# A change to a kernel

A Trainium2 kernel in raw Bass. Each change is traced through the code before it is run; then its result is given, and at the end why.

## The inputs

The reference program's inputs, by name, type and shape:

~~~text
x: float32 [8, 256, 288]
cond_1152: float32 [8, 288]
L0_cond_qkv_w: float32 [288, 864]
L0_cond_qkv_b: float32 [864]
L0_cond_proj_w: float32 [288, 288]
L0_cond_proj_b: float32 [288]
L0_cond_fc1_w: float32 [288, 1152]
L0_cond_fc1_b: float32 [1152]
L0_cond_fc2_w: float32 [1152, 288]
L0_cond_fc2_b: float32 [288]
L0_cond_ada_w: float32 [288, 1728]
L0_cond_ada_b: float32 [1728]
L1_cond_g1: float32 [1]
L1_cond_g2: float32 [1]
L1_cond_qkv_w: float32 [864, 288]
L1_cond_qkv_b: float32 [864]
L1_cond_qg: float32 [1]
L1_cond_kg: float32 [1]
L1_cond_proj_w: float32 [288, 288]
L1_cond_proj_b: float32 [288]
L1_cond_fc1_w: float32 [1152, 288]
L1_cond_fc1_b: float32 [1152]
L1_cond_fc2_w: float32 [288, 1152]
L1_cond_fc2_b: float32 [288]
L1_cond_ada_w: float32 [1728, 288]
L1_cond_ada_b: float32 [1728]
~~~

## The kernel

This version passes the check below. Parts that the changes do not touch are left out, as marked.

~~~python
from contextlib import ExitStack
import numpy as np
import concourse.bass as bass
from concourse import mybir
F32 = mybir.dt.float32
F32R = mybir.dt.float32r
U32 = mybir.dt.uint32
I32 = mybir.dt.int32
ALU = mybir.AluOpType
ACT = mybir.ActivationFunctionType
AX = mybir.AxisListType
P = 128
NB = 8
NU = 2 * NB
TOK = 256
NT = TOK // P
D = 288
H = 16
DH = D // H
# ... lines 20 to 22 left out
GH, NG = 4, 4
# ... lines 24 to 28 left out
BLK = BH * DH
QKW = 2 * D
KDATA = 3 * DH
KMAX = KDATA + 8
KSUM = KMAX + 1
# ... lines 34 to 42 left out
M0, M1, S0, S1, V0, V1, W0, W1 = range(8)
PASSES = ((0, 0, P), (1, 1, P), (0, 3, P), (1, 4, P), (3, 0, P), (4, 1, P), (2, 2, KREM))
COL_BLOCKS = ((0, BLK), (BLK, 2 * BLK), (2 * BLK, 3 * BLK), (3 * BLK, 4 * BLK), (4 * BLK, QKW))
def wait(eng, sem, value):
    if value > 0:
        eng.wait_ge(sem, value)
def is_unit(u):
    return 0 <= u < NU
def layer_of(u):
    return u // NB
# ... lines 53 to 63 left out
    rows = [(3, 0, 0, 0, 4, 0, DH), (3, 72, 1, 0, 3, 0, DH), (3, 126, 1, 3, 1, 0, 2),
            (4, 0, 1, 3, 1, 2, 16), (4, 16, 2, 0, 4, 0, DH), (4, 88, 3, 0, 2, 0, DH), (4, 124, 3, 2, 1, 0, 4)]
# ... lines 66 to 74 left out
def build(nc, A, out):
    with ExitStack() as ctx:
        sb = lambda name, shape, dt=F32: ctx.enter_context(nc.sbuf_tensor(name, shape, dt))
        sem = lambda name: ctx.enter_context(nc.semaphore(name))
# ... lines 79 to 107 left out
        stack = sb("stack", [P, 2, 2, H // 2 * TOK], F32R)
# ... lines 109 to 116 left out
        nm = sb("nm", [2 * H, TOK], F32R)
# ... lines 118 to 122 left out
        with ExitStack() as at:
            sw = lambda name, shape, dt=F32R: at.enter_context(nc.sbuf_tensor(name, shape, dt))
            wqkv = sw("wqkv", [P, 5, 3 * D])
            wproj = sw("wproj", [P, 5, D])
# ... lines 127 to 131 left out
        with ExitStack() as at:
            sw = lambda name, shape: at.enter_context(nc.sbuf_tensor(name, shape, F32))
# ... lines 134 to 137 left out
        with ExitStack() as at:
            sw = lambda name, shape: at.enter_context(nc.sbuf_tensor(name, shape, F32))
# ... lines 140 to 149 left out
        ps = ctx.enter_context(nc.psum_tensor("ps", [P, 8, 512], F32))
        x_mid = nc.dram_tensor("x_mid", (NB, TOK, D), F32, kind="Internal").ap()
# ... lines 152 to 162 left out
        wt_done, wr_done = sem("wt_done"), sem("wr_done")
        xp_in, xr_in = sem("xp_in"), [sem("xr_in0"), sem("xr_in1")]
        gate_a_in, gate_m_in = sem("gate_a_in"), sem("gate_m_in")
        stack_in, nm_in, v_in = ([sem(f"{s}{p}") for p in range(2)] for s in ("stack_in", "nm_in", "v_in"))
        v_out, stored = sem("v_out"), sem("stored")
        bn_done, aggr_done, var_done, rstd_done = (sem(s) for s in ("bn_done", "aggr_done", "var_done", "rstd_done"))
        z_done, zt_ps, y_done, hi_done, rem_done, lo_done = (
            sem(s) for s in ("z_done", "zt_ps", "y_done", "hi_done", "rem_done", "lo_done"))
        qk_ps, qkr_ps, qkh_done, qkl_done = (sem(s) for s in ("qk_ps", "qkr_ps", "qkh_done", "qkl_done"))
# ... lines 172 to 174 left out
        ordq_done, ordk_done, wide_done = sem("ordq_done"), sem("ordk_done"), sem("wide_done")
        mx_ps, mx_done, nt_ps, nm_done = (sem(s) for s in ("mx_ps", "mx_done", "nt_ps", "nm_done"))
        sc_ps, exp_done, av_ps, osb_done = (sem(s) for s in ("sc_ps", "exp_done", "av_ps", "osb_done"))
        ot_ps, rcp_done, orow_done, or_ps, ohi_done, olo_done = (
            sem(s) for s in ("ot_ps", "rcp_done", "orow_done", "or_ps", "ohi_done", "olo_done"))
        pj_ps, gated_done, x_att = (sem(s) for s in ("pj_ps", "gated_done", "x_att"))
        f1_ps, gelu_done, ghi_done, glo_done = (sem(s) for s in ("f1_ps", "gelu_done", "ghi_done", "glo_done"))
        f2_ps, f2g_done, x_mlp = (sem(s) for s in ("f2_ps", "f2g_done", "x_mlp"))
        def q_of(u, phase):
            return NORM_AT[("attention", "mlp")[phase], u]
# ... lines 185 to 190 left out
        def _(sp):
# ... lines 192 to 206 left out
            def load_wqkv(layer):
                for blk, slot in ((0, 3), (1, 4), (2, 2)):
                    to, w = wqkv_raw[:, slot, :], A[f"wqkv{layer}"][:, blk, :]
# ... lines 210 to 213 left out
            def load_wproj(layer):
                w = A[f"wproj{layer}"]
                heads = w.rearrange("(j e) g n -> g j e n", j=GH)
                for slot, row, g, j, nj, d, nd in PROJ_ROWS:
                    src = heads[g, j:j + nj, d:d + nd, :] if nj > 1 else heads[g, j, d:d + nd, :]
                    sp.dma_start(wproj_raw[row:row + nj * nd, slot, :], src).then_inc(wp_in, 16)
                for row in (3 * REM, 3 * REM + 1):
                    sp.dma_start(wproj_raw[row:row + 1, 2, :], w[DH:DH + 1, 0, :]).then_inc(wp_in, 16)
# ... lines 222 to 224 left out
            def load_xp(u):
                b = u % NB
                if u > 0:
                    sp.wait_ge(z_done, 4 * q_of(u - 1, 0) + 4)
                for half in range(NT):
                    if layer_of(u) == 0:
                        src = A["x"][b, P * half:P * half + P, :].rearrange("(j r) d -> r j d", r=H)
                    else:
                        sp.wait_ge(stored, 16 * (b + 1))
                        src = x_mid[b, P * half:P * half + P, :]
                    sp.dma_start(xp[:, half, :], src).then_inc(xp_in, 16)
            def load_xr(u):
# ... lines 237 to 239 left out
                src = A["x"] if layer_of(u) == 0 else x_mid
                sp.dma_start(xr[:, u % 2, :, :], src[b].rearrange("(t p) d -> p t d", p=P)).then_inc(xr_in[u % 2], 16)
            def load_gate_a(u):
                wait(sp, gated_done, 2 * u)
                sp.dma_start(gate_a[:, :], gates_dram[layer_of(u), u % NB, 0, :].partition_broadcast(P)).then_inc(gate_a_in, 16)
            def load_gate_m(u):
                wait(sp, f2g_done, 2 * u)
# ... lines 247 to 251 left out
            def store_gates(layer):
                sp.wait_ge(rows_set, 2 * layer + 2)
                wait(sp, tanh_done, layer)
                sp.dma_start(gates_dram[layer].rearrange("b g d -> b (g d)"), ada_rows[layer]).then_inc(gates_out, 16)
            def stack_rows(u, side):
                par = u % 2 if layer_of(u) == 1 else 0
                if u <= NB:
                    wait(sp, ordq_done, 2 * u)
                    wait(sp, ordk_done, 2 * u)
# ... lines 261 to 263 left out
                for half in range(2):
                    for part, tile in enumerate((qk_h, qk_h, qk_l) if side == 0 else (qk_h, qk_l, qk_h)):
                        if tile is qk_l:
                            sp.wait_ge(qkl_done, 3 * u + 1 + side)
                        rows = slice(64 * half + DH * part, 64 * half + DH * part + DH)
                        cols = tile[0:BLK, 2 * TOK * side:2 * TOK * (side + 1)]
                        if layer_of(u) == 0:
                            to = stack[rows, par, side, 0:14 * P].rearrange("d (h a t) -> d h a t", h=7, a=2)
                            src = cols.rearrange("r (a f t) -> r a f t", a=2, f=2)[:, :, half, :]
                        else:
                            to = stack[rows, par, side, 0:7 * TOK].rearrange("d (h t) -> d h t", h=7)
                            src = cols[:, half * TOK:(half + 1) * TOK]
                        sp.dma_start(to.bitcast(F32), src.bitcast(F32)).then_inc(stacked(u)[0], 16)
            def stack_tail(u):
                par = u % 2 if layer_of(u) == 1 else 0
                sp.wait_ge(qkh_done, 3 * u + 3)
                sp.wait_ge(qkl_done, 3 * u + 3)
                for side in range(2):
                    for half in range(2):
                        for part, tile in enumerate((qk_h, qk_h, qk_l) if side == 0 else (qk_h, qk_l, qk_h)):
                            rows = slice(64 * half + DH * part, 64 * half + DH * part + DH)
                            if layer_of(u) == 0:
                                to = stack[rows, par, side, 14 * P:16 * P].rearrange("d (h t) -> d h t", h=2)
                                src = tile[2 * DH * side:2 * DH * (side + 1), 4 * TOK + half * P:4 * TOK + (half + 1) * P]
                            else:
                                to = stack[rows, par, side, 7 * TOK:8 * TOK]
                                src = tile[2 * DH * side + half:2 * DH * (side + 1):2, 4 * TOK:5 * TOK]
                            sp.dma_start(to.bitcast(F32), src.bitcast(F32)).then_inc(stacked(u)[0], 16)
            def clear_pattern(u):
# ... lines 293 to 296 left out
                for half in range(2):
                    sp.dma_start(stack[64 * half + KDATA:64 * half + KMAX, u % 2, 1, :].rearrange("p (h t) -> p h t", t=P).bitcast(F32),
                                 apart_r[:, 2, :].unsqueeze(1).to_broadcast([8, H, P]).bitcast(F32)).then_inc(zero_in[u % 2], 16)
            def v_to_groups(u):
                par = u % 2
                sp.wait_ge(v_done, 2 * u + 2)
                wait(sp, v_in[par], 16 * (u // 2))
                for half in range(2):
                    sp.dma_start(v_dram[par].rearrange("(j f r) d -> f r j d", f=2, r=H)[half], v_row[:, half, :]).then_inc(v_out, 16)
                sp.wait_ge(v_out, 32 * u + 32)
                wait(sp, av_ps, 4 * (u - 1))
                sp.dma_start(v_sb[:, par, :, 0:DH],
                             v_dram[par].rearrange("(j g) (h d) -> h j g d", j=8, h=H)).then_inc(v_in[par], 16)
# ... lines 310 to 319 left out
            for half in range(2):
                for side in range(2):
                    sp.dma_start(stack[64 * half + KDATA:64 * half + KMAX, 0, side, :].rearrange("p (h t) -> p h t", t=P).bitcast(F32),
                                 apart_r[:, side, :].unsqueeze(1).to_broadcast([8, H, P]).bitcast(F32)).then_inc(fill_in, 16)
                sp.dma_start(stack[64 * half + KMAX:64 * half + KSUM, 0, 1, :].rearrange("p (h t) -> p h t", t=P).bitcast(F32),
                             ones_r[0:1, :].unsqueeze(1).to_broadcast([1, H, P]).bitcast(F32)).then_inc(fill_in, 16)
            def step(n):
# ... lines 327 to 333 left out
                if O == 7:
                    sp.wait_ge(pj_ps, 2 * NB)
# ... lines 336 to 377 left out
        def _(pool):
            def norm_scale(u, phase):
                q = q_of(u, phase)
                k = phase
# ... lines 382 to 393 left out
            def h_lo(u, phase):
                q = q_of(u, phase)
                pool.wait_ge(hi_done, q + 1)
                pool.tensor_tensor(hs[:, phase, 3:5, :], y[:, 0:2, :], hs[:, phase, 0:2, :].bitcast(F32),
                                   ALU.subtract).then_inc(lo_done, 1)
            def add_attention(u, t):
                pool.wait_ge(gated_done, 2 * u + t + 1)
# ... lines 401 to 410 left out
            def qk_norm(u, t):
                m = u - NB
                pool.wait_ge(rs_chain, 12 * m + 12)
                main = qk_row[:, t, 0:4 * BLK].rearrange("p (b d h) -> p b d h", b=4, d=DH)
                scale = rs[:, t, 0:28].rearrange("p (b h) -> p b h", b=4)
                pool.tensor_tensor(main, main, scale.unsqueeze(2).to_broadcast([P, 4, DH, 7]), ALU.mult)
                rest = qk_row[:, t, 4 * BLK:QKW].rearrange("p (s d i) -> p s d i", s=2, d=DH)
                scale = rs[:, t, 28:32].rearrange("p (s i) -> p s i", s=2)
                pool.tensor_tensor(rest, rest, scale.unsqueeze(2).to_broadcast([P, 2, DH, 2]), ALU.mult).then_inc(norm_done, 1)
# ... lines 420 to 424 left out
            def w2_low(layer, c):
                m = slice(3 * c, 3 * c + 3)
                pool.wait_ge(w2_hi, 3 * layer + c + 1)
                pool.tensor_tensor(w2[:, 1, m, :], w2_raw[:, 1, m, :], w2[:, 0, m, :].bitcast(F32), ALU.subtract).then_inc(w2_lo, 1)
            def step(n):
# ... lines 430 to 442 left out
                if R == 8:
                    blocks_low(wqkv_raw, wqkv, 1, wq_hi, wq_lo)
                if O == 7:
                    blocks_low(wproj_raw, wproj, 1, wp_hi, wp_lo)
                if O == 8:
                    blocks_low(w1_raw, w1, 1, w1_hi, w1_lo)
                if is_unit(G):
                    add_mlp(G, 1)
                if is_unit(O):
# ... lines 452 to 464 stand in the diff
                    blocks_low(w1_raw, w1, 0, w1_hi, w1_lo)
                if n == 0:
                    for c in range(3):
                        w2_low(0, c)
            pool.memset(floor[:, :], EPS0)
            pool.memset(neg_half[:, :], -0.5).then_inc(pool_set, 1)
            pool.wait_ge(pool_set, 1)
            pool.memset(stack[:, 0, :, :].rearrange("p a t -> p (a t)").bitcast(F32), 0.0)
            pool.memset(v_sb[:, :, :, DH + 1:32].rearrange("p a t e -> p (a t) e"), 0.0)
            pool.memset(v_sb[:, :, :, DH:DH + 1].rearrange("p a t e -> p (a t) e"), 1.0).then_inc(set_up, 1)
            blocks_low(wqkv_raw, wqkv, 0, wq_hi, wq_lo)
# ... lines 476 to 478 left out
        def _(act):
            def blocks_high(raw, w, layer, w_in, dmas, hi, tmp, width):
# ... lines 481 to 483 left out
                for c in range(0, width, QKW):
                    end = min(c + QKW, width)
                    wait(act, wr_done, tmp)
                    act.activation(sq[0:KREM, 0:end - c].bitcast(F32R), raw[0:KREM, 2, c:end], ACT.Copy).then_inc(wt_done, 1)
                    tmp += 1
            def w2_high(layer):
                act.wait_ge(w2_in, 48 * (layer + 1))
                for c in range(3):
                    m = slice(3 * c, 3 * c + 3)
                    act.activation(w2[:, 0, m, :], w2_raw[:, 1, m, :], ACT.Copy).then_inc(w2_hi, 1)
            def modulate(u, phase):
                q = q_of(u, phase)
                wait(act, rem_done, q)
                wait(act, lo_done, q)
                act.wait_ge(mod_set, (1 if phase == 0 else 2) if layer_of(u) == 0 else 3)
                for blk in range(3):
                    rows = P if blk < 2 else 3 * REM
                    act.wait_ge(zt_ps, 2 * q + (1 if blk < 2 else 2))
                    src = ps[0:rows, M0, blk * TOK:(blk + 1) * TOK] if blk < 2 else ps[0:rows, M1, 0:TOK]
                    b = u % NB
                    act.activation(y[0:rows, blk, :], src, ACT.Identity, bias=mod[0:rows, layer_of(u), 2 * phase, blk, b:b + 1],
                                   scale=mod[0:rows, layer_of(u), 2 * phase + 1, blk, b:b + 1]).then_inc(y_done, 1)
            def qk_high(u, part):
# ... lines 507 to 512 left out
                rows, cols = (BLK, 2 * TOK) if part < 2 else (4 * DH, TOK)
                bank = (S0, S1, S0)[part] if layer_of(u) == 0 else W1
                act.activation(qk_h[0:rows, 2 * TOK * part:2 * TOK * part + cols], ps[0:rows, bank, 0:cols], ACT.Copy,
                               scale=qk_gain[0:rows, layer_of(u), part:part + 1]).then_inc(qkh_done, 1)
            def row_out(u, i):
                m = u - NB
                act.wait_ge(qkr_ps, 4 * m + i + 1)
                if i == 0:
                    wait(act, ht_ps, 3 * m)
                    act.wait_ge(v_out, 32 * NB)
                act.activation(qk_row[:, i // 2, (i % 2) * D:(i % 2 + 1) * D], ps[:, (S0, S1)[i % 2], 0:D], ACT.Copy).then_inc(row_done, 1)
            def squares(u, t):
                m = u - NB
                act.wait_ge(row_done, 4 * m + 2 * t + 2)
                wait(act, ss_done, 2 * m + t)
                if t == 0 and u in (NB, NB + 2, NB + 3):
                    act.wait_ge(wr_done, {NB: 7, NB + 2: 8, NB + 3: 10}[u])
                act.activation(sq[:, :], qk_row[:, t, :], ACT.Square).then_inc(sq_done, 1)
            def values_out(u, t):
                act.wait_ge(v_ps, 2 * u + t + 1)
                if layer_of(u) == 0:
                    wait(act, v_out, 32 * u)
                    act.activation(v_row[:, t, :], ps[:, (V0, V1)[t], 0:D], ACT.Copy).then_inc(v_done, 1)
                else:
                    wait(act, av_ps, 4 * (u - 1))
                    act.activation(v_sb[:, u % 2, t * H:(t + 1) * H, 0:DH],
                                   ps[:, (V0, V1)[t], 0:D].rearrange("p (h d) -> p h d", h=H), ACT.Copy).then_inc(v_done, 1)
            def exps(u, e):
                i = n_half(u) + e
                act.wait_ge(sc_ps, i + 1)
                if layer_of(u) == 0:
                    wait(act, av_ps, 4 * (u - 1) + e // 2 + 1)
# ... lines 545 to 550 left out
                act.activation(prob[:, i % RING, :], ps[:, (S0, S1)[e % 2], :], ACT.Exp).then_inc(exp_done, 1)
            def o_copy(u, g):
                act.wait_ge(av_ps, 4 * u + g + 1)
                wait(act, ot_ps, 2 * u)
                act.activation(o_sb[:, g, :], ps[:, (V0, V1)[g % 2], (g // 2) * TOK:(g // 2 + 1) * TOK], ACT.Copy).then_inc(osb_done, 1)
            def o_high(u):
                act.wait_ge(or_ps, 2 * u + 1)
                wait(act, f1_ps, NM * u)
                act.activation(hs[:, 1, 0:2, :].rearrange("p a t -> p (a t)"), ps[:, M0, :], ACT.Copy).then_inc(ohi_done, 1)
                act.wait_ge(or_ps, 2 * u + 2)
                act.activation(hs[0:3 * REM, 1, 2, :], ps[0:3 * REM, M1, 0:TOK], ACT.Copy).then_inc(ohi_done, 1)
            def gelu(u, m):
                act.wait_ge(f1_ps, NM * u + m + 1)
                if m % 3 == 0:
                    wait(act, glo_done, 3 * u + m // 3 - 1)
                func = ACT.Gelu if layer_of(u) == 0 else ACT.Gelu_apprx_tanh
                act.activation(g_y[:, (u + m // 3) % 2, m % 3, :], ps[:, (W0, W1)[m % 2], 0:TOK], func).then_inc(gelu_done, 1)
            def g_high(u, j):
                act.wait_ge(gelu_done, NM * u + 3 * j + 3)
                wait(act, f2_ps, 2 * u)
# ... lines 571 to 588 stand in the diff
                    act.wait_ge(fill_in, 16 * 6)
                    wait(act, sc_ps, n_half(u))
                groups = slice(8 * part, 8 * part + 8)
                act.activation(stack[:, 1, 0, :].rearrange("p (r h j) -> p r h j", r=H, h=H)[:, groups, :, :],
                               stack[:, 0, 0, :].rearrange("p (h r j) -> p r h j", r=H, h=H)[:, groups, :, :].bitcast(F32),
                               ACT.Copy).then_inc(ordq_done, 1)
            def step(n):
# ... lines 596 to 631 left out
                if R == 8:
                    blocks_high(wqkv_raw, wqkv, 1, wq_in, WQ_DMAS, wq_hi, 5, 3 * D)
                if O == 7:
                    act.wait_ge(ss_done, 2 * (R - NB))
                    blocks_high(wproj_raw, wproj, 1, wp_in, WP_DMAS, wp_hi, 7, D)
# ... lines 637 to 653 left out
                for i in range(pieces):
# ... lines 655 to 660 left out
                        if i in (1, 3, 4):
                            qk_high(R, (1, 3, 4).index(i))
                        elif i >= 5:
                            values_out(R, i - 5)
                    else:
                        if i < 4:
# ... lines 667 to 674 stand in the diff
                if is_unit(O):
                    g_high(O, 2)
                if G == 7:
                    w2_high(1)
                if n == -2:
                    act.wait_ge(b2_chain, 2)
                    blocks_high(wproj_raw, wproj, 0, wp_in, WP_DMAS, wp_hi, 2, D)
# ... lines 682 to 689 left out
            blocks_high(wqkv_raw, wqkv, 0, wq_in, WQ_DMAS, wq_hi, 0, 3 * D)
# ... lines 691 to 693 left out
        def _(dve):
# ... lines 695 to 701 left out
            def conditions(layer, part):
                dve.wait_ge(ada_ps, 1 if (layer, part) == (0, 0) else 3 * layer + 3)
                for phase in ((0,) if layer == 0 and part == 0 else (1,) if layer == 0 else (0, 1)):
                    if layer == 1 and part == 1:
                        break
                    src = ps[:, W0, 6 * NB * phase:6 * NB * (phase + 1)].rearrange("p (k c b) -> p k c b", k=2, c=3)
                    shift, scale = mod[:, layer, 2 * phase, :, :], mod[:, layer, 2 * phase + 1, :, :]
                    dve.tensor_copy(shift[:, 0:2, :], src[:, 0, 0:2, :])
                    for r in range(3):
                        rows = slice(REM * r, REM * r + REM)
                        dve.tensor_copy(shift[rows, 2, :], src[0:REM, 0, 2, :])
                    for rows, of, blks in [(slice(0, P), slice(0, P), slice(0, 2))] + [
                            (slice(REM * r, REM * r + REM), slice(0, REM), slice(2, 3)) for r in range(3)]:
                        if layer == 0:
                            last = dve.tensor_scalar(scale[rows, blks, :], src[of, 1, blks, :], 1.0, None, ALU.add)
                        else:
                            last = dve.tensor_scalar(scale[rows, blks, :], src[of, 1, blks, :], 1.0, gains[of, phase:phase + 1],
# ... lines 719 to 721 left out
            def gate_rows(layer):
                dve.wait_ge(ada_ps, 3 * layer + 3)
                for i in range(2):
                    src = ps[0:NB, W0, 96:96 + D] if i == 0 else ps[0:NB, W1, 0:D]
                    dve.tensor_copy(ada_rows[layer][:, i * D:(i + 1) * D], src).then_inc(rows_set, 1)
            def stats(u, phase):
                q = q_of(u, phase)
                for t in range(NT):
                    if phase == 0:
                        if t == 0:
                            dve.wait_ge(xp_in, 32 * (u + 1))
                        src = xp[:, t, :]
                    else:
                        dve.wait_ge(x_att, 2 * u + t + 1)
                        src = xr[:, u % 2, t, :]
                    dve.bn_stats(bn[:, phase, t, :], src).then_inc(bn_done, 1)
                for t in range(NT):
                    dve.wait_ge(bn_done, 2 * q + t + 1)
                    dve.bn_aggr(mv[:, phase, t, :], bn[:, phase, t, :]).then_inc(aggr_done, 1)
            def normalize(u, phase):
                q = q_of(u, phase)
                dve.wait_ge(rstd_done, q + 1)
                wait(dve, zt_ps, 2 * q)
                for t in range(NT):
                    src = xp[:, t, :] if phase == 0 else xr[:, u % 2, t, :]
                    rest = z[:, t, 2 * P:ZW].rearrange("p (a r) -> p a r", a=3)
                    wide = src[:, 2 * P:D].unsqueeze(1).to_broadcast([P, 3, REM])
                    for to, x_in in ((z[:, t, 0:2 * P], src[:, 0:2 * P]), (rest, wide)):
                        if layer_of(u) == 0:
                            ins = dve.tensor_scalar(to, x_in, mv[:, phase, t, 0:1], rstd[:, phase, t:t + 1],
                                                    ALU.subtract, ALU.mult)
                        else:
                            ins = dve.tensor_scalar(to, x_in, rstd[:, phase, t:t + 1], None, ALU.mult)
                        ins.then_inc(z_done, 1)
            def h_hi(u, phase):
                q = q_of(u, phase)
                dve.wait_ge(y_done, 3 * q + 3)
                if phase == 0:
                    wait(dve, v_ps, 2 * u)
                else:
                    dve.wait_ge(pj_ps, 2 * u + 2)
                dve.tensor_copy(hs[:, phase, 0:3, :], y[:, :, :]).then_inc(hi_done, 1)
                dve.wait_ge(hi_done, q + 1)
                low = slice(2 * REM, 3 * REM)
                dve.tensor_tensor(hs[low, phase, 2, :], y[low, 2, :], hs[low, phase, 2, :].bitcast(F32),
                                  ALU.subtract).then_inc(rem_done, 1)
            def qk_low(u, part):
                dve.wait_ge(qkh_done, 3 * u + part + 1)
                rows, cols = (BLK, 2 * TOK) if part < 2 else (4 * DH, TOK)
                bank = (S0, S1, S0)[part] if layer_of(u) == 0 else W1
                at = slice(2 * TOK * part, 2 * TOK * part + cols)
                dve.scalar_tensor_tensor(out=qk_l[0:rows, at], in0=ps[0:rows, bank, 0:cols],
                                         scalar=qk_gain[0:rows, layer_of(u), part:part + 1], in1=qk_h[0:rows, at].bitcast(F32),
                                         op0=ALU.mult, op1=ALU.subtract).then_inc(qkl_done, 1)
            def head_sums(u, t):
                m = u - NB
                dve.wait_ge(sq_done, 2 * m + t + 1)
                if t == 0:
                    wait(dve, norm_done, 2 * m)
                dve.tensor_reduce(ss[:, t, 0:28].rearrange("p (b h) -> p b h", b=4),
                                  sq[:, 0:4 * BLK].rearrange("p (b d h) -> p b h d", b=4, d=DH), AX.X, ALU.add)
                dve.tensor_reduce(ss[:, t, 28:32].rearrange("p (s i) -> p s i", s=2),
                                  sq[:, 4 * BLK:QKW].rearrange("p (s d i) -> p s i d", s=2, d=DH),
                                  AX.X, ALU.add).then_inc(ss_done, 1)
# ... lines 786 to 803 left out
            def maxima(u, e):
                dve.wait_ge(mx_ps, n_half(u) + e + 1)
                if e == 0:
                    wait(dve, nt_ps, u)
                src = ps[:, (M0, M1)[e % 2], :]
                if layer_of(u) == 0:
                    at = H * (e % 2) + 4 * (e // 2)
                    dve.tensor_reduce(mx[:, at:at + 4], src.rearrange("p (c t) -> p c t", c=4), AX.X, ALU.max).then_inc(mx_done, 1)
                else:
                    at = 8 * (e % 2) + e // 2
                    dve.tensor_reduce(mx[:, at:NT * H:H], src.rearrange("p (a t) -> p a t", a=NT), AX.X, ALU.max).then_inc(mx_done, 1)
            def order_k(u, part):
                if part == 0:
                    dve.wait_ge(*stacked(u))
                    dve.wait_ge(fill_in, 16 * 6)
                    wait(dve, sc_ps, n_half(u))
                groups = slice(8 * part, 8 * part + 8)
                dve.tensor_copy(stack[:, 1, 1, :].rearrange("p (r h j) -> p r h j", r=H, h=H)[:, groups, :, :],
                                stack[:, 0, 1, :].rearrange("p (h r j) -> p r h j", r=H, h=H)[:, groups, :, :].bitcast(F32)
                                ).then_inc(ordk_done, 1)
            def o_normalize(u):
                for t in range(NT):
                    dve.wait_ge(ot_ps, 2 * u + t + 1)
                    o = ps[:, (V0, V1)[t], :].rearrange("p (h e) -> p h e", h=H)
                    dve.reciprocal(rcp[:, t, :], o[:, :, DH]).then_inc(rcp_done, 1)
                wait(dve, or_ps, 2 * u)
                for t in range(NT):
                    dve.wait_ge(rcp_done, 2 * u + t + 1)
                    o = ps[:, (V0, V1)[t], :].rearrange("p (h e) -> p h e", h=H)
                    dve.tensor_tensor(o_row[:, t, 0:D].rearrange("p (h d) -> p h d", h=H), o[:, :, 0:DH],
                                      rcp[:, t, :].unsqueeze(2).to_broadcast([P, H, DH]), ALU.mult).then_inc(orow_done, 1)
                dve.wait_ge(orow_done, 2 * u + 2)
                dve.tensor_copy(o_row[:, :, D:ZW].rearrange("p t (a r) -> p t a r", a=2),
                                o_row[:, :, 2 * P:D].unsqueeze(2).to_broadcast([P, NT, 2, REM])).then_inc(wide_done, 1)
            def o_low(u):
                dve.wait_ge(ohi_done, 2 * u + 1)
                dve.tensor_tensor(hs[:, 1, 3:5, :].rearrange("p a t -> p (a t)"), ps[:, M0, :],
                                  hs[:, 1, 0:2, :].rearrange("p a t -> p (a t)").bitcast(F32), ALU.subtract).then_inc(olo_done, 1)
                dve.wait_ge(ohi_done, 2 * u + 2)
                low = slice(2 * REM, 3 * REM)
                dve.tensor_tensor(hs[low, 1, 2, :], ps[low, M1, 0:TOK], hs[low, 1, 2, :].bitcast(F32),
                                  ALU.subtract).then_inc(olo_done, 1)
            def gated(u, t):
                dve.wait_ge(pj_ps, 2 * u + t + 1)
                if t == 0:
                    dve.wait_ge(gate_a_in, 16 * (u + 1))
                wait(dve, x_mlp, 2 * (u - 2) + t + 1 if u >= 2 else 0)
                dve.tensor_tensor(res[:, t, :], ps[:, (M0, M1)[t], 0:D], gate_a[:, :], ALU.mult).then_inc(gated_done, 1)
            def mlp_gated(u, t):
# ... lines 853 to 855 left out
                wait(dve, x_att, 2 * min(u + 1, NU - 1) + t + 1)
                dve.tensor_tensor(res[:, t, :], ps[:, (W0, W1)[t], 0:D], gate_m[:, :], ALU.mult).then_inc(f2g_done, 1)
            def step(n):
# ... lines 859 to 872 left out
                if is_unit(O):
                    gated(O, 0)
                if is_unit(R):
                    normalize(R, 0)
                if is_unit(O):
                    gated(O, 1)
# ... lines 879 to 904 stand in the diff
                        maxima(X, 2 * k + 1)
# ... lines 906 to 913 stand in the diff
                    conditions(0, 1)
                    gate_rows(0)
                if n == -1:
                    conditions(1, 0)
                    gate_rows(1)
# ... lines 919 to 926 left out
            for side in range(2):
                dve.tensor_copy(apart_r[:, side, :].rearrange("p (r j) -> p r j", j=TG),
                                apart[:, side, :].rearrange("p (j g) -> p g j", j=TG)[:, 0:H, :])
# ... lines 930 to 951 left out
            blocks_rest(wqkv_raw, wqkv, 0, 3 * D)
# ... lines 953 to 961 left out
        def _(pe):
            def condition(layer, part):
# ... lines 964 to 978 left out
                for phase in phases:
                    for kind in range(2 * phase, 2 * phase + 2):
                        for blk in range(3):
                            at = 6 * NB * phase + ((kind % 2) * 3 + blk) * NB
# ... lines 983 to 998 left out
            def transpose_z(u, phase):
                q = q_of(u, phase)
                pe.wait_ge(z_done, 4 * q + 4)
                wait(pe, y_done, 3 * q)
                for blk in range(2):
                    for t in range(NT):
                        ins = pe.transpose(ps[:, M0, blk * TOK + t * P:blk * TOK + (t + 1) * P],
                                           z[:, t, blk * P:(blk + 1) * P], ident[:, :])
                ins.then_inc(zt_ps, 1)
                for t in range(NT):
                    ins = pe.transpose(ps[0:3 * REM, M1, t * P:(t + 1) * P],
                                       z[:, t, 2 * P:ZW], ident[:, :])
                ins.then_inc(zt_ps, 1)
            def o_transpose(u):
                pe.wait_ge(osb_done, 4 * u + 4)
                pe.wait_ge(v_done, 2 * min(u + 3, NU))
                for t in range(NT):
                    for g in range(4):
                        ins = pe.transpose(ps[:, (V0, V1)[t], g * P:(g + 1) * P], o_sb[:, g, t * P:(t + 1) * P], ident[:, :])
# ... lines 1018 to 1046 stand in the diff
                to = ps[0:hi - lo, at[0], at[1]:at[1] + TOK]
# ... lines 1048 to 1053 stand in the diff
            def qk_rows(u, i):
# ... lines 1055 to 1061 stand in the diff
                else:
                    wait(pe, v_done, 2 * u)
                rows_product((V0, V1)[t], 0, t, wqkv, slice(2 * D, 3 * D)).then_inc(v_ps, 1)
            def heads_transpose(u, part):
                m = u - NB
                if part == 0:
# ... lines 1068 to 1077 left out
            def tile_group(half, side, r, rows):
                return stack[64 * half:64 * half + rows, 1, side, r * P:(r + 1) * P]
            def max_scores(u, k):
                par = u % 2
# ... lines 1082 to 1085 left out
                if k == 0:
                    if layer_of(u) == 1:
                        pe.wait_ge(*stacked(u))
                        if u < NB + 2:
                            pe.wait_ge(zero_in[par], 32)
                    if is_unit(u - 2):
                        pe.wait_ge(y_done, 3 * q_of(u - 2, 1) + 3)
                    elif is_unit(u + 1):
                        pe.wait_ge(y_done, 3 * q_of(u + 1, 0) + 3)
                else:
                    pe.wait_ge(mx_done, base + 2 * k)
                if layer_of(u) == 0:
                    for c in range(4):
                        for half in range(2):
                            ins = pe.matmul(ps[:, (M0, M1)[half], c * P:(c + 1) * P], tile_group(half, 0, 4 * k + c, KMAX),
                                            tile_group(half, 1, 4 * k + c, KMAX), start=True, stop=True)
                            if c == 3:
                                ins.then_inc(mx_ps, 1)
                else:
                    for t in range(NT):
                        for half in range(2):
                            rows = slice(64 * half, 64 * half + KMAX)
                            ins = pe.matmul(ps[:, (M0, M1)[half], t * TOK:(t + 1) * TOK],
                                            stack[rows, par, 0, k * TOK + t * P:k * TOK + (t + 1) * P],
                                            stack[rows, par, 1, k * TOK:(k + 1) * TOK], start=True, stop=True)
                            if t == 1:
                                ins.then_inc(mx_ps, 1)
            def transpose_max(u):
                pe.wait_ge(mx_done, n_half(u + 1))
                if layer_of(u) == 0:
                    pe.transpose(ps[0:2 * H, M0, 0:P], mx[:, :], ident[:, :]).then_inc(nt_ps, 1)
                else:
                    for t in range(NT):
                        ins = pe.transpose(ps[0:H, M0, t * P:(t + 1) * P], mx[:, t * H:(t + 1) * H], ident[:, :])
                    ins.then_inc(nt_ps, 1)
            def scores(u, k):
# ... lines 1122 to 1128 stand in the diff
                    else:
                        pe.wait_ge(row_done, 4 * (last - NB) + 4)
                        pe.wait_ge(qkl_done, 3 * NB)
                else:
                    pe.wait_ge(exp_done, base + 2 * k)
                if layer_of(u) == 0:
                    for c in range(4):
                        for half in range(2):
                            ins = pe.matmul(ps[:, (S0, S1)[half], c * P:(c + 1) * P], tile_group(half, 1, 4 * k + c, KSUM),
                                            tile_group(half, 0, 4 * k + c, KSUM), start=True, stop=True)
                            if c == 3:
                                ins.then_inc(sc_ps, 1)
                else:
                    for t in range(NT):
                        for half in range(2):
                            rows = slice(64 * half, 64 * half + KSUM)
                            ins = pe.matmul(ps[:, (S0, S1)[half], t * TOK:(t + 1) * TOK],
                                            stack[rows, par, 1, k * TOK + t * P:k * TOK + (t + 1) * P],
                                            stack[rows, par, 0, k * TOK:(k + 1) * TOK], start=True, stop=True)
                            if t == 1:
                                ins.then_inc(sc_ps, 1)
            def prob_v(u, g):
                par = u % 2
                base = n_half(u)
                bank, at = (V0, V1)[g % 2], (g // 2) * TOK
                if g == 0:
                    if is_unit(u - 1):
                        pe.wait_ge(orow_done, 2 * u)
                    if layer_of(u) == 0:
                        pe.wait_ge(v_in[par], 16 * (u // 2 + 1))
# ... lines 1159 to 1161 left out
                if layer_of(u) == 0:
                    pe.wait_ge(exp_done, base + 2 * g + 2)
                    for half in range(2):
                        for c in range(4):
                            to = ps[32 * c:32 * c + 32, bank, at:at + TOK].rearrange("p (h f j) -> p f h j", f=2, j=8)[:, half, :, :]
                            ins = pe.matmul(to, v_sb[:, par, H * half + 4 * g + c, :],
                                            prob[:, (base + 2 * g + half) % RING, c * P:(c + 1) * P], start=True, stop=True)
                else:
                    pe.wait_ge(exp_done, base + 4 * g + 4)
                    for t in range(NT):
                        for j in range(4):
                            h = 4 * g + j
                            ins = pe.matmul(ps[32 * j:32 * j + 32, bank, at:at + TOK], v_sb[:, par, t * H + h, :],
                                            prob[:, (base + h) % RING, t * TOK:(t + 1) * TOK], start=(t == 0), stop=(t == NT - 1))
# ... lines 1176 to 1183 stand in the diff
                        pe.wait_ge(wr_done, 5 if u == 0 else 10)
                elif m == 1:
                    wait(pe, f2g_done, 2 * u)
# ... lines 1187 to 1192 stand in the diff
            def fc2(u, t, part):
                if part == 0:
                    pe.wait_ge(gelu_done, NM * (u + 1))
                    if t == 1 and is_unit(u + 3) and layer_of(u + 3) == 1:
                        pe.wait_ge(qkl_done, 3 * (u + 3) + 3)
                    if t == 0 and u % NB == 0:
# ... lines 1199 to 1209 left out
            def step(n):
# ... lines 1211 to 1245 left out
                if is_unit(R):
                    if is_unit(O):
                        pe.wait_ge(gated_done, 2 * O + 2)
                    elif is_unit(S):
                        pe.wait_ge(nm_done, S + 1)
                    transpose_z(R, 0)
                chunk(4)
                down(4)
                chunk(5)
# ... lines 1255 to 1265 stand in the diff
                    prob_v(S, 2)
                if is_unit(S):
                    prob_v(S, 3)
                front = n_front(R)
# ... lines 1270 to 1277 stand in the diff
                    if is_unit(S):
                        pe.wait_ge(exp_done, n_half(S + 1))
                    elif R > 0:
                        pe.wait_ge(qkl_done, 3 * R)
                for i in range(pieces):
                    if i >= front:
# ... lines 1284 to 1308 left out
def kernel(**inputs):
# ... lines 1310 to 1319 left out
    order = [h * DH + d for blk in (range(0, 2 * BH, 2), range(1, 2 * BH, 2), range(2 * BH, H)) for d in range(DH) for h in blk]
    cols = np.array(order + [D + o for o in order] + list(range(2 * D, 3 * D)))
# ... lines 1322 to 1325 left out
    for layer in range(2):
        g = lambda name: a[f"L{layer}_cond_{name}"]
        turn = (lambda w: w) if layer == 0 else (lambda w: w.T)
        wqkv = blocks(turn(g("qkv_w"))[:, cols])
        wqkv[3 * REM:KREM, 2] = g("qkv_b")[cols]
        w1 = blocks(turn(g("fc1_w")))
        w1[3 * REM:KREM, 2] = g("fc1_b")
        wproj = np.zeros((P, NG, D), f32)
        pw = turn(g("proj_w")).reshape(NG, GH, DH, D)
        for j in range(GH):
            wproj[32 * j:32 * j + DH] = pw[:, j].transpose(1, 0, 2)
        wproj[DH, 0] = g("proj_b")
        ins[f"wqkv{layer}"], ins[f"w1{layer}"], ins[f"wproj{layer}"] = wqkv, w1, wproj
# ... lines 1339 to 1350 left out
    ins["apart"] = np.ascontiguousarray(np.broadcast_to(
        np.stack([own.astype(f32), np.where(own, 0.0, -BIG).astype(f32)], axis=1), (TG, 2, TOK)))
    ins["ident"] = np.eye(P, dtype=f32)
    rows = np.arange(P)
# ... lines 1355 to 1360 left out
    A = {k: nc.dram_tensor(f"in_{k}", v.shape, F32, kind="ExternalInput").ap() for k, v in ins.items()}
# ... lines 1362 to 1365 left out
~~~

## The check

Each version is built for the chip and then run in the instruction-level simulator with its race detector on. The run must end, and the outputs must be finite and agree with the reference within bounds. A version can fail by a data race, a semaphore race, a deadlock, NaN or inf, wrong values, a read of memory that it has not written, or a refusal by the build. The simulator fills memory that was never written with NaN and refuses most reads of bytes that still belong to an earlier tile.

## Change 1, to the kernel above

~~~diff
--- before.py
+++ after.py
@@ -452,13 +452,14 @@
                     h_lo(O, 1)
                 if is_unit(O):
                     g_low(O, 0)
+                if is_unit(R) and layer_of(R) == 1:
+                    qk_norm(R, 0)
+                    qk_norm(R, 1)
+                if is_unit(O):
                     g_low(O, 1)
                 if G == 7:
                     for c in range(3):
                         w2_low(1, c)
-                if is_unit(R) and layer_of(R) == 1:
-                    qk_norm(R, 0)
-                    qk_norm(R, 1)
                 if n == -2:
                     blocks_low(wproj_raw, wproj, 0, wp_hi, wp_lo)
                 if n == -1:
@@ -571,18 +572,19 @@
                 act.activation(g_hi[:, 3 * j:3 * j + 3, :], g_y[:, (u + j) % 2, :, :], ACT.Copy).then_inc(ghi_done, 1)
             def negate_max(u):
                 act.wait_ge(nt_ps, u + 1)
-                wait(act, nm_in[(u - 1) % 2], 32 * ((u - 1) // 2 + 1) if u > 0 else 0)
+                wait(act, nm_in[(u - 1) % 2], 16 * ((u - 1) // 2 + 1) if u > 0 else 0)
                 rows, cols = (2 * H, P) if layer_of(u) == 0 else (H, TOK)
                 act.activation(nm[0:rows, 0:cols], ps[0:rows, M0, 0:cols], ACT.Copy, scale=-1.0).then_inc(nm_done, 1)
             def max_rows(u):
                 par = u % 2
                 act.wait_ge(nm_done, u + 1)
-                for half in range(2):
-                    if layer_of(u) == 0:
-                        row, src = stack[64 * half + KMAX:64 * half + KSUM, 1, 0, :], nm[H * half:H * half + H, 0:P]
-                    else:
-                        row, src = stack[64 * half + KMAX:64 * half + KSUM, par, 0, :], nm[8 * half:8 * half + 8, :]
-                    act.dma_start(row.bitcast(F32), src.bitcast(F32)).then_inc(nm_in[par], 16)
+                if layer_of(u) == 0:
+                    rows = stack[KMAX:KMAX + 65:64, 1, 0, :].rearrange("p (g t) -> p g t", t=P)
+                    src = nm[0:2 * H, 0:P]
+                else:
+                    rows = stack[KMAX:KMAX + 65:64, par, 0, :].rearrange("p (g t) -> p g t", t=TOK)
+                    src = nm[0:H, :]
+                act.dma_start(rows.bitcast(F32), src.bitcast(F32)).then_inc(nm_in[par], 16)
             def order_q(u, part):
                 if part == 0:
                     act.wait_ge(*stacked(u))
@@ -667,8 +669,8 @@
                             row_out(R, i)
                         else:
                             values_out(R, i - 4)
-                        if i in (2, 4):
-                            squares(R, i // 2 - 1)
+                        if i in (2, 5):
+                            squares(R, i // 3)
                     if i == turn:
                         negate_max(X)
                         max_rows(X)
@@ -879,26 +881,30 @@
                     stats(O, 1)
                 if is_unit(G):
                     mlp_gated(G, 0)
+                if is_unit(O):
+                    normalize(O, 1)
                 if is_unit(R):
                     h_hi(R, 0)
-                if is_unit(O):
-                    normalize(O, 1)
                 if R == 8:
                     blocks_rest(wqkv_raw, wqkv, 5, 3 * D)
                 if O == 7:
                     blocks_rest(wproj_raw, wproj, 7, D)
                 if O == 8:
                     blocks_rest(w1_raw, w1, 8, F)
+                if is_unit(X) and layer_of(X) == 0:
+                    order_k(X, 0)
                 if is_unit(G):
                     mlp_gated(G, 1)
                 if is_unit(O):
                     h_hi(O, 1)
                 if is_unit(X) and layer_of(X) == 0:
-                    order_k(X, 0)
                     order_k(X, 1)
-                if is_unit(X) and layer_of(X) == 1:
-                    for e in range(16):
-                        maxima(X, e)
+                for k in range(8):
+                    if is_unit(X) and layer_of(X) == 1:
+                        maxima(X, 2 * k)
+                        maxima(X, 2 * k + 1)
+                    if is_unit(R) and layer_of(R) == 1 and layer_of(X) == 1 and k in (2, 6):
+                        head_sums(R, k // 4)
                 for k in range(4):
                     if is_unit(X) and layer_of(X) == 0:
                         maxima(X, 2 * k)
@@ -906,8 +912,9 @@
                     if is_unit(R) and layer_of(R) == 0 and k < 3:
                         qk_low(R, k)
                 if is_unit(R) and layer_of(R) == 1:
-                    head_sums(R, 0)
-                    head_sums(R, 1)
+                    if layer_of(X) == 0:
+                        head_sums(R, 0)
+                        head_sums(R, 1)
                     rsqrt_heads(R)
                 if n == -2:
                     blocks_rest(wproj_raw, wproj, 2, D)
@@ -1018,29 +1025,37 @@
                     ins.then_inc(ot_ps, 1)
             def o_transpose_back(u):
                 pe.wait_ge(orow_done, 2 * u + 2)
-                pe.wait_ge(wide_done, u + 1)
                 pe.wait_ge(nm_done, min(u + 2, NU))
                 for blk in range(2):
                     for t in range(NT):
                         ins = pe.transpose(ps[:, M0, blk * TOK + t * P:blk * TOK + (t + 1) * P],
                                            o_row[:, t, blk * P:(blk + 1) * P], ident[:, :])
                 ins.then_inc(or_ps, 1)
+                pe.wait_ge(wide_done, u + 1)
                 for t in range(NT):
                     ins = pe.transpose(ps[0:3 * REM, M1, t * P:(t + 1) * P],
                                        o_row[:, t, 2 * P:ZW], ident[:, :])
                 ins.then_inc(or_ps, 1)
-            def rows_product(bank, k, t, w, cols):
+            def h_low_ready(u, phase):
+                pe.wait_ge(lo_done, q_of(u, phase) + 1)
+                pe.wait_ge(rem_done, q_of(u, phase) + 1)
+            def rows_product(bank, k, t, w, cols, low_ready=None):
                 for n, (a, b, rows) in enumerate(PASSES):
+                    if n == 4 and low_ready is not None:
+                        low_ready()
                     ins = pe.matmul(ps[:, bank, 0:D], hs[0:rows, k, a, t * P:(t + 1) * P], w[0:rows, b, cols],
                                     start=(n == 0), stop=(n == len(PASSES) - 1))
                 return ins
             def project(u, t):
+                def low_ready():
+                    pe.wait_ge(olo_done, 2 * u + 2)
                 if t == 0:
-                    pe.wait_ge(olo_done, 2 * u + 2)
+                    pe.wait_ge(ohi_done, 2 * u + 2)
+                    pe.wait_ge(olo_done, 2 * u + 1)
                     if u % NB == 0:
                         pe.wait_ge(wp_lo, 2 * (layer_of(u) + 1))
                         pe.wait_ge(wr_done, 3 if u == 0 else 8)
-                rows_product((M0, M1)[t], 1, t, wproj, slice(0, D)).then_inc(pj_ps, 1)
+                rows_product((M0, M1)[t], 1, t, wproj, slice(0, D), low_ready if t == 0 else None).then_inc(pj_ps, 1)
             def qk_block(u, i):
                 lo, hi = COL_BLOCKS[i]
                 at = (S0, 0) if i in (0, 4) else (S0, TOK) if i == 1 else (S1, 0) if i == 2 else (S1, TOK)
@@ -1048,6 +1063,8 @@
                 if i == 4:
                     pe.wait_ge(qkl_done, 3 * u + 1)
                 for n, (a, b, rows) in enumerate(PASSES):
+                    if i == 0 and n == 4:
+                        h_low_ready(u, 0)
                     ins = pe.matmul(to, wqkv[0:rows, b, lo:hi], hs[0:rows, 0, a, :], start=(n == 0), stop=(n == len(PASSES) - 1))
                 if i in (1, 3, 4):
                     ins.then_inc(qk_ps, 1)
@@ -1055,7 +1072,8 @@
                 m = u - NB
                 if i >= 2:
                     pe.wait_ge(row_done, 4 * m + i - 1)
-                rows_product((S0, S1)[i % 2], 0, i // 2, wqkv, slice((i % 2) * D, (i % 2 + 1) * D)).then_inc(qkr_ps, 1)
+                rows_product((S0, S1)[i % 2], 0, i // 2, wqkv, slice((i % 2) * D, (i % 2 + 1) * D),
+                             (lambda: h_low_ready(u, 0)) if i == 0 else None).then_inc(qkr_ps, 1)
             def values(u, t):
                 if is_unit(u - 2):
                     pe.wait_ge(osb_done, 4 * (u - 2) + t + 3)
@@ -1122,7 +1140,7 @@
                 par = u % 2
                 base = n_half(u)
                 if k == 0:
-                    pe.wait_ge(nm_in[par], 32 * (u // 2 + 1))
+                    pe.wait_ge(nm_in[par], 16 * (u // 2 + 1))
                     last = min(u + 1, NU - 1)
                     if layer_of(last) == 0:
                         pe.wait_ge(qkl_done, 3 * last + 3)
@@ -1176,8 +1194,7 @@
                 ins.then_inc(av_ps, 1)
             def fc1(u, m):
                 if m == 0:
-                    pe.wait_ge(rem_done, q_of(u, 1) + 1)
-                    pe.wait_ge(lo_done, q_of(u, 1) + 1)
+                    pe.wait_ge(hi_done, q_of(u, 1) + 1)
                     wait(pe, f2g_done, 2 * u - 1)
                     if u % NB == 0:
                         pe.wait_ge(w1_lo, 2 * (layer_of(u) + 1))
@@ -1187,6 +1204,8 @@
                 else:
                     pe.wait_ge(gelu_done, NM * u + m - 1)
                 for n, (a, b, rows) in enumerate(PASSES):
+                    if m == 0 and n == 4:
+                        h_low_ready(u, 1)
                     ins = pe.matmul(ps[:, (W0, W1)[m % 2], 0:TOK], w1[0:rows, b, m * P:(m + 1) * P], hs[0:rows, 1, a, :],
                                     start=(n == 0), stop=(n == len(PASSES) - 1))
                 ins.then_inc(f1_ps, 1)
@@ -1255,11 +1274,11 @@
                 down(5)
                 if is_unit(S):
                     prob_v(S, 1)
+                if is_unit(O):
+                    pe.wait_ge(gated_done, 2 * O + 2)
+                    transpose_z(O, 1)
                 chunk(6)
                 down(6)
-                if is_unit(O):
-                    pe.wait_ge(gated_done, 2 * O + 2)
-                    transpose_z(O, 1)
                 chunk(7)
                 down(7)
                 if is_unit(S):
@@ -1270,8 +1289,7 @@
                 pieces = front + (NM if is_unit(O) else 0)
                 chunks, turn = max_after(X, front) if is_unit(X) else ((), -1)
                 if is_unit(R):
-                    pe.wait_ge(rem_done, q_of(R, 0) + 1)
-                    pe.wait_ge(lo_done, q_of(R, 0) + 1)
+                    pe.wait_ge(hi_done, q_of(R, 0) + 1)
                     if R % NB == 0:
                         pe.wait_ge(wq_lo, 2 * (layer_of(R) + 1))
                         pe.wait_ge(wr_done, 2 if R == 0 else 7)
~~~

### Trace

1. Hunks in order.
- Pool step: `qk_norm(R, 0/1)` moves ahead of `g_low(O, 1)`; `norm_done`, `glo_done`.
- Act `negate_max`/`max_rows`: two DMAs into row KMAX of each half become one; `nm_in` thresholds go from 32 to 16 per unit.
- Act step: `squares(R, 1)` moves from piece 4 to piece 5; `sq`, `sq_done`.
- DVE step: `normalize(O, 1)` before `h_hi(R, 0)`; `order_k(X, 0)` before `mlp_gated(G, 1)`; `head_sums` placed among the layer-1 maxima.
- PE: `wide_done` waits later; the low-part waits (`lo_done`, `rem_done`, `olo_done` 2u+2) move to pass n == 4; start waits become `hi_done`, or in `project` `ohi_done` 2u+2 and `olo_done` 2u+1.
- PE `scores`: `nm_in` threshold 16.
- PE step: `transpose_z(O, 1)` ahead of `chunk(6)`.

2. The single DMA. D = 288 and H = 16 give DH = 18, KDATA = 54, KMAX = 62. `KMAX:KMAX + 65:64` is 62:127:64, so partitions 62 and 126: the same rows as 64*half + 62. Layer 0: the destination is [2, 16, 128] and the source is `nm[0:32, 0:128]`, 4096 elements each. Row 62 takes nm rows 0..15 and row 126 takes 16..31, as `nm[H * half:...]` did. Layer 1: [2, 8, 256] against nm rows 0..15 of 256; row 126 takes 8..15. Is the destination legal? Dim 0 alone steps partitions and the later dims stay inside a 2048-element row, which meets the DMA rule in the Trainium skill's DMA page. The old transfer paired [1, 2048] with [16, 128], so unequal shapes of equal count already pass the builder. Each element is named once.

3. `nm_in` counts. Unit 0 puts nm_in[0] at 16, unit 1 puts nm_in[1] at 16, unit 2 puts nm_in[0] at 32. `scores(0, 0)` waits 16, `scores(2, 0)` waits 32, `scores(15, 0)` waits 16*8 = 128, which is what eight odd units give. `negate_max(1)` waits nm_in[0] >= 16 and `negate_max(15)` waits nm_in[0] >= 128 (units 0..14 even). Can two units on one parity be in flight together? `negate_max(u)` waits for u-1, and in turn u-1 waited for u-2, so the counts are unambiguous. Any other `nm_in` wait would be in left-out lines.

4. Late low waits. PASSES reads hs blocks 0, 1, 0, 1 at n = 0..3, then 3, 4, 2. `hi_done` follows the `tensor_copy` to hs blocks 0:3. Does `h_lo` or the remainder subtraction write what n < 4 reads? They write blocks 3:5 and block 2, so no. At n = 4 both `lo_done` and `rem_done` are waited for. Later blocks (i >= 1, m >= 1, t = 1) follow on PE, where matmuls run in program order. `qk_block` gates i == 0, `qk_rows` passes the lambda at i == 0, `fc1` gates m == 0.

5. `project`: t = 0 writes M0. Are M0's readers finished? `o_high`'s first copy is under `ohi_done` 2u+2, and `o_low`'s first subtraction under `olo_done` 2u+1. The second subtraction reads M1 while PE writes M0: different banks, so no collision. M1 is written at t = 1, after the n == 4 wait for `olo_done` 2u+2. That wait also precedes the n = 6 read of block 2.

6. `o_transpose_back`: the first four transposes read o_row columns 0:256, produced under `orow_done` 2u+2. The wide copy writes D:ZW only. The last pair reads 2P:ZW after `wide_done`. Closed.

7. DVE swap. z and y have a single copy. With q' = q_of(O, 1), `normalize(O, 1)` waits `zt_ps, 2 * q'`, so the z of the previous norm is consumed. Does that wait need `h_hi(R, 0)`, now behind it? `transpose_z(R, 0)` needs z_done and earlier `y_done`, not this `h_hi`. `modulate(O, 1)` still waits `rem_done` and `lo_done` at q', so y is not overwritten before `h_hi(R, 0)` and `h_lo` have read it. One cycle is conceivable: Pool running `h_lo(R, 0)` before `norm_scale(O, 1)`. That Pool order is left out, so no fault can be shown from it.

8. `transpose_z(O, 1)` before `chunk(6)`. Its waits are `gated_done` 2O+2 (M0 and M1 read), `z_done` 4q'+4, and `y_done` 3q' (`modulate(R, 0)` has read M0 and M1). DVE reaches `normalize(O, 1)` after `gated`, `stats(O, 1)` and `mlp_gated(G, 0)`. The last needs the t = 0 fc2 result; the piece map of `down` is left out. `modulate(R, 0)` must stand on Act before the exps of chunk 6; its place is left out, though its source is transposed before `chunk(4)`. Banks M0/M1 are disjoint from S0/S1 of the scores and W0/W1 of fc2.

9. `order_k(X, 0)` waits `sc_ps, n_half(u)`, all scores of S. Does `chunk(7)` need `mlp_gated(G, 1)` or `h_hi(O, 1)`, now behind? Scores need `exp_done`; exps need `sc_ps` and `av_ps`. An intervening `modulate(O, 1)` needs `h_hi(R, 0)`, which is ahead of `order_k`. `order_k` writes stack[:, 1, 1], whose score reads are covered by that wait. No printed cycle.

10. Layer-1 head sums. For R = 9, X = 8: maxima 0..5, `head_sums(9, 0)`, maxima 6..13, `head_sums(9, 1)`, maxima 14, 15. `sq_done` 2m+1 comes from Act piece 2, `sq_done` 2m+2 from piece 5: 2//3 = 0, 5//3 = 1. The single `sq` is protected by `wait(act, ss_done, 2 * m + t)`. For R = 8, X = 7, the maxima are layer 0 and both sums run in the later branch. No unit is summed twice or missed.

11. Can this circle? `max_scores(X, 3)` waits base+6, already met before `head_sums(R, 0)`. `max_scores(X, 4)` waits base+8, so PE must have issued `qk_rows(R, 2)` first. `max_scores(X, 7)` waits base+14, met before `head_sums(R, 1)`. `transpose_max(X)` waits for all 16, so it must follow `values(R, 1)`, piece 5, and Act's `negate_max` must come at i >= 5; at i == 5 `squares` stands before `if i == turn`. `max_after(X, front)`, which sets `turn`, is left out. Its name and its `front` argument (six pieces for layer 1) suggest a turn in or after the fc1 pieces, but this is the thinnest point.

12. Pool: `qk_norm(R)` waits `rs_chain` from the end of the DVE step, delaying `g_low(O, 1)`. Does Act need it sooner? `gelu(O, 6)` waits `glo_done` 3u+1, given by `g_low(O, 0)`, which is still ahead. `gelu(O+1, 0)` waits 3u+2, in the next step. `squares` and `row_out` come in earlier Act pieces than any gelu. No printed cycle.

13. Weighing. The data side closes everywhere: rows, counts, banks and the n == 4 gates. The riskiest new access is PE's early write of M0 in `project`, closed by `pe.wait_ge(olo_done, 2 * u + 1)` with `ohi_done` 2u+2. What remains is a possible deadlock through left-out positions (`turn`, the Pool order of `norm_scale` and `h_lo`, the Act place of `modulate`). No printed line makes one, so a pass is the forecast.

Verdict before the run: it passes the check (chance of passing: 80 in 100).

### Result

The version passed the check. It also gave the right result on a Trainium2 chip.

## Why change 1 passed

A near version failed with a data race:

~~~text
PsumBankConflict: PSUM bank conflict (core 0): PE WRITE(ps) and the earlier DVE READ(ps) both use PSUM bank 0, partitions 0-31, and nothing orders them: the earlier instruction is DVE instruction #130 and engine PE is only synchronized with DVE instructions through #129.
Prior Instruction I-3897 : DVE TensorTensor wait:S[ohi_done]>=1 out=[dt.float32r@hs_set+2048:[[2560, 128], [1, 512]]] in=[dt.float32@ps_set:[[4096, 128], [1, 512]], dt.float32@hs_set+1280:[[2560, 128], [1, 512]]] op=AluOpType.subtract  update:S[olo_done]++1
[cut]
~~~

From that version to this one:

~~~diff
--- before.py
+++ after.py
@@ -904,5 +904,5 @@
                         maxima(X, 2 * k)
                         maxima(X, 2 * k + 1)
-                    if is_unit(R) and layer_of(R) == 1 and k in (2, 6):
+                    if is_unit(R) and layer_of(R) == 1 and layer_of(X) == 1 and k in (2, 6):
                         head_sums(R, k // 4)
                 for k in range(4):
@@ -913,4 +913,7 @@
                         qk_low(R, k)
                 if is_unit(R) and layer_of(R) == 1:
+                    if layer_of(X) == 0:
+                        head_sums(R, 0)
+                        head_sums(R, 1)
                     rsqrt_heads(R)
                 if n == -2:
@@ -1049,4 +1052,5 @@
                 if t == 0:
                     pe.wait_ge(ohi_done, 2 * u + 2)
+                    pe.wait_ge(olo_done, 2 * u + 1)
                     if u % NB == 0:
                         pe.wait_ge(wp_lo, 2 * (layer_of(u) + 1))
~~~

The easiest place to break is `project(u, 0)`. The kernel before the change began with `pe.wait_ge(olo_done, 2 * u + 2)`, which covered both `o_low` subtractions. The change moves that wait to pass n == 4, while pass n == 0 already writes bank M0 with `start=True`. The first subtraction in `o_low` reads that bank, `ps[:, M0, :]`. `ohi_done` at 2u + 2 proves only that Act's copies are done.

Before pass n == 4 the near version had no `olo_done` wait: `project(0, 0)` began with the `ohi_done` wait and the two weight waits, `wp_lo` and `wr_done`. Its message names a PE write and DVE instruction #130, a subtract waiting on `ohi_done>=1`, reading 128 partitions by 512 of `ps` and raising `olo_done`. With M0 = 0 this is the first subtraction of `o_low(0)` on bank 0. The printed part of the message does not name the PE write. The only PE line that differs between the two versions is the wait at the head of `project`, so the write is one of the matmuls of `project(0, 0)` before pass n == 4. The differing `head_sums` lines are on DVE and do not order PE's write after that subtraction. PE was synchronized with DVE only through #129.

This version adds `pe.wait_ge(olo_done, 2 * u + 1)`, which that subtraction meets. The second subtraction reads M1 and rewrites hs block 2. PE writes M1 at t = 1 and reads block 2 last, both after `low_ready`.

The deciding rule is in the message and in the Trainium skill's PSUM page: two engines on one bank and quadrant need an order. That page gives a hardware error for a collision.

The trace in hindsight. The forecast was right. Step 5 decided it, and step 13 named the same access and wait as the riskiest. Recounted against the code: the PASSES order, the `nm_in` thresholds 16, 32 and 128, the partitions 62 and 126, and the maxima positions around `head_sums`. Steps 7, 8 and 11 rested partly on left-out lines (the Pool order, the places of `modulate` and `down`, and `max_after`), and step 12's order of Act pieces was partly assumed. The completed run settles the deadlock doubts for this build, and the chip gave the right result.

To carry over. When a wait at the head of an accumulation group is moved to a later pass, check whether it also protected the output PSUM bank from an earlier reader, and keep at the first matmul the part of the count that covers that reader.
